# Recurrence chain: four state buffers and output gating moved out of the per-chunk step

A Trainium2 kernel in raw Bass, reviewed for correctness before it was run.

## The reference

~~~python
import numpy as np
import jax
import jax.numpy as jnp
def _softmax(x, axis=-1):
    return jax.nn.softmax(x, axis=axis)
def _gelu(x):
    return jax.nn.gelu(x, approximate=True)
def _silu(x):
    return jax.nn.silu(x)
def _sigmoid(x):
    return jax.nn.sigmoid(x)
def _layernorm(x, axis=-1, eps=1e-05):
    m = jnp.mean(x, axis=axis, keepdims=True)
    v = jnp.var(x, axis=axis, keepdims=True)
    return (x - m) / jnp.sqrt(v + eps)
def _scatter_add(tgt, idx, src, axis=0):
    return tgt.at[idx].add(src)
def _segment_sum(src, seg, n):
    return jax.ops.segment_sum(src, seg, n)
kernel_name = 'mk_decoder_postln_d1_seqx_r4_5eb078'
def setup_inputs(seed: int=0):
    np.random.seed(seed)
    _w = jnp.asarray
    def _rec_inputs():
        import jax
        import jax.numpy as jnp
        _rk = jax.random.key(seed)
        x = 6.313e-05 + 0.9998 * jax.random.normal(jax.random.fold_in(_rk, 1), (4, 1024, 256), jnp.float32)
        _lenS = 1024 - jax.random.randint(jax.random.fold_in(_rk, 7), (4,), 0, max(1, 1024 // 4) + 1, jnp.int32)
        _lenS2 = 154 - jax.random.randint(jax.random.fold_in(_rk, 8), (4,), 0, max(1, 154 // 4) + 1, jnp.int32)
        _ctx_1024P = jax.random.normal(jax.random.fold_in(_rk, 11), (4, 16, 256), jnp.float32)
        _ctx_1024c = jax.random.dirichlet(jax.random.fold_in(_rk, 511), 0.3 * jnp.ones((16,), jnp.float32), (4, 154))
        _ctx_1024t = jnp.einsum('bsk,bkd->bsd', _ctx_1024c, _ctx_1024P)
        _ctx_1024t = _ctx_1024t * jax.lax.rsqrt(jnp.mean(jnp.square(_ctx_1024t)) + 1e-12) * 0.953939
        ctx_1024 = -0.000214406 + 1.00034 * (_ctx_1024t + 0.3 * jax.random.normal(jax.random.fold_in(_rk, 611), (4, 154, 256), jnp.float32))
        return (x, ctx_1024)
    x, ctx_1024 = _rec_inputs()
    def _L0_attn_setup():
        import jax, jax.numpy as jnp
        import numpy as np
        D_MODEL = 256
        EXPAND = 2
        D_INNER = D_MODEL * EXPAND
        C = 8
        B, T = (4, 512)
        key = jax.random.key(seed)
        ks = jax.random.split(key, 8)
        x = jax.random.normal(ks[0], (B, T, D_MODEL), jnp.float32)
        a = np.log(1.0 / np.exp(np.log(0.999) / C) - 1.0)
        b = np.log(1.0 / np.exp(np.log(0.9) / C) - 1.0)
        omega = (a + (b - a) * jax.random.uniform(ks[1], (1, 1, D_INNER))).astype(jnp.float32)
        s = 0.02
        Win = (jax.random.normal(ks[2], (2 * D_INNER, D_MODEL)) * s).astype(jnp.float32)
        Wl = (jax.random.normal(ks[3], (D_INNER, D_INNER)) * s).astype(jnp.float32)
        bl = jnp.zeros((D_INNER,), jnp.float32)
        Wv = (jax.random.normal(ks[4], (D_INNER, D_INNER)) * s).astype(jnp.float32)
        bv = jnp.zeros((D_INNER,), jnp.float32)
        Wout = (jax.random.normal(ks[5], (D_MODEL, D_INNER)) * s).astype(jnp.float32)
        return dict(x=x, omega=omega, Win=Win, Wl=Wl, bl=bl, Wv=Wv, bv=bv, Wout=Wout)
    _L0_attn_all = _L0_attn_setup()
    _L0_attn_in = {k: v for k, v in _L0_attn_all.items() if k in ('omega', 'Win', 'Wl', 'bl', 'Wv', 'bv', 'Wout')}
    del _L0_attn_all
    def _L0_xattn_setup():
        import jax, jax.numpy as jnp
        import numpy as np
        from jax import lax
        BIG = jnp.float32(1e+30)
        def _pairwise_euclidean(a, b):
            aa = jnp.sum(a * a, axis=-1)[:, None]
            bb = jnp.sum(b * b, axis=-1)[None, :]
            ab = a @ b.T
            return jnp.sqrt(jnp.maximum(aa + bb - 2.0 * ab, 0.0))
        def _dtw_cost(D):
            row0 = jnp.cumsum(D[0])
            def row_step(prev_row, d_row):
                first = d_row[0] + prev_row[0]
                def col_step(left, inp):
                    d_ij, up, diag = inp
                    r = d_ij + jnp.minimum(jnp.minimum(up, left), diag)
                    return (r, r)
                _, rest = lax.scan(col_step, first, (d_row[1:], prev_row[1:], prev_row[:-1]))
                row = jnp.concatenate([first[None], rest])
                return (row, row)
            _, rows = lax.scan(row_step, row0, D[1:])
            return jnp.concatenate([row0[None], rows], axis=0)
        def _backtrack(R, T1, T2):
            L = T1 + T2 - 1
            def step(carry, _):
                i, j, done = carry
                valid = jnp.logical_not(done)
                cd = jnp.where((i > 0) & (j > 0), R[jnp.maximum(i - 1, 0), jnp.maximum(j - 1, 0)], BIG)
                cu = jnp.where(i > 0, R[jnp.maximum(i - 1, 0), j], BIG)
                cl = jnp.where(j > 0, R[i, jnp.maximum(j - 1, 0)], BIG)
                choice = jnp.argmin(jnp.stack([cd, cu, cl]))
                ni = jnp.where(choice <= 1, i - 1, i)
                nj = jnp.where((choice == 0) | (choice == 2), j - 1, j)
                at_origin = (i == 0) & (j == 0)
                ni = jnp.where(at_origin, 0, ni)
                nj = jnp.where(at_origin, 0, nj)
                return ((ni, nj, done | at_origin), (i, j, valid))
            init = (jnp.int32(T1 - 1), jnp.int32(T2 - 1), jnp.bool_(False))
            _, (i_idx, j_idx, valid) = lax.scan(step, init, None, length=L)
            return (i_idx, j_idx, valid)
        def _align_one(small, large):
            T_small, d = small.shape
            T_large = large.shape[0]
            D = _pairwise_euclidean(small, large)
            R = _dtw_cost(D)
            i_idx, j_idx, valid = _backtrack(R, T_small, T_large)
            contrib = small[i_idx] * valid[:, None].astype(small.dtype)
            expanded = jnp.zeros((T_large, d), dtype=small.dtype).at[j_idx].add(contrib)
            return expanded
        key = jax.random.key(seed)
        k1, k2 = jax.random.split(key)
        teacher = jax.random.normal(k1, (16, 100, 256), dtype=jnp.float32)
        student = jax.random.normal(k2, (16, 150, 256), dtype=jnp.float32)
        return {'teacher_features': teacher, 'student_features': student}
    _L0_xattn_all = _L0_xattn_setup()
    _L0_xattn_in = {k: v for k, v in _L0_xattn_all.items() if k in ()}
    del _L0_xattn_all
    def _L0_ffn_setup():
        import jax, jax.numpy as jnp
        import numpy as np
        B, N, D = (4, 512, 256)
        SPARSITY = 0.01
        key = jax.random.key(seed)
        k1, k2, k3 = jax.random.split(key, 3)
        x = jax.random.normal(k1, (B, N, D), dtype=jnp.float32)
        spatial = jax.random.normal(k2, (D, D), dtype=jnp.float32) * 0.02
        freq = jnp.fft.fft(spatial, axis=-1)
        k = int(D * SPARSITY)
        mag = jnp.abs(freq)
        kth = jax.lax.top_k(mag, k)[0][:, -1:]
        w_sparse = jnp.where(mag >= kth, freq, 0.0 + 0j)
        bias = jax.random.normal(k3, (D,), dtype=jnp.float32) * 0.01
        return {'x': x, 'w_freq_real': jnp.real(w_sparse).astype(jnp.float32), 'w_freq_imag': jnp.imag(w_sparse).astype(jnp.float32), 'bias': bias}
    _L0_ffn_all = _L0_ffn_setup()
    _L0_ffn_in = {k: v for k, v in _L0_ffn_all.items() if k in ('w_freq_real', 'w_freq_imag', 'bias')}
    del _L0_ffn_all
    return {'x': x, 'ctx_1024': ctx_1024, 'L0_attn_omega': _L0_attn_in['omega'], 'L0_attn_Win': _L0_attn_in['Win'], 'L0_attn_Wl': _L0_attn_in['Wl'], 'L0_attn_bl': _L0_attn_in['bl'], 'L0_attn_Wv': _L0_attn_in['Wv'], 'L0_attn_bv': _L0_attn_in['bv'], 'L0_attn_Wout': _L0_attn_in['Wout'], 'L0_ffn_w_freq_real': _L0_ffn_in['w_freq_real'], 'L0_ffn_w_freq_imag': _L0_ffn_in['w_freq_imag'], 'L0_ffn_bias': _L0_ffn_in['bias']}
def reference(x, ctx_1024, L0_attn_omega, L0_attn_Win, L0_attn_Wl, L0_attn_bl, L0_attn_Wv, L0_attn_bv, L0_attn_Wout, L0_ffn_w_freq_real, L0_ffn_w_freq_imag, L0_ffn_bias):
    import jax
    import jax.numpy as jnp
    def _L0_attn_ref(x, omega, Win, Wl, bl, Wv, bv, Wout):
        import jax, jax.numpy as jnp
        import numpy as np
        D_MODEL = 256
        EXPAND = 2
        D_INNER = D_MODEL * EXPAND
        C = 8
        B, T = (4, 512)
        xz = jnp.einsum('btd,ed->bte', x, Win)
        xi, z = jnp.split(xz, 2, axis=-1)
        log_lam = -C * jax.nn.softplus(omega) * jax.nn.sigmoid(jnp.einsum('bti,ji->btj', xi, Wl) + bl)
        lam = jnp.exp(log_lam)
        v = jnp.einsum('bti,ji->btj', xi, Wv) + bv
        h0 = xi[:, 0]
        def step(h_prev, inp):
            x_t, v_t, lam_t = inp
            vh = jnp.sum(v_t * h_prev, axis=-1, keepdims=True)
            vv = jnp.sum(v_t * v_t, axis=-1, keepdims=True)
            Qh = h_prev - 2.0 * v_t * (vh / vv)
            h = lam_t * Qh + (1.0 - lam_t) * x_t
            return (h, h)
        xs = (jnp.swapaxes(xi[:, 1:], 0, 1), jnp.swapaxes(v[:, 1:], 0, 1), jnp.swapaxes(lam[:, 1:], 0, 1))
        _, hs = jax.lax.scan(step, h0, xs)
        h = jnp.concatenate([h0[:, None], jnp.swapaxes(hs, 0, 1)], axis=1)
        return jnp.einsum('bti,di->btd', jax.nn.silu(z) * h, Wout)
    def _L0_xattn_ref(teacher_features, student_features):
        import jax, jax.numpy as jnp
        import numpy as np
        from jax import lax
        BIG = jnp.float32(1e+30)
        def _pairwise_euclidean(a, b):
            aa = jnp.sum(a * a, axis=-1)[:, None]
            bb = jnp.sum(b * b, axis=-1)[None, :]
            ab = a @ b.T
            return jnp.sqrt(jnp.maximum(aa + bb - 2.0 * ab, 0.0))
        def _dtw_cost(D):
            row0 = jnp.cumsum(D[0])
            def row_step(prev_row, d_row):
                first = d_row[0] + prev_row[0]
                def col_step(left, inp):
                    d_ij, up, diag = inp
                    r = d_ij + jnp.minimum(jnp.minimum(up, left), diag)
                    return (r, r)
                _, rest = lax.scan(col_step, first, (d_row[1:], prev_row[1:], prev_row[:-1]))
                row = jnp.concatenate([first[None], rest])
                return (row, row)
            _, rows = lax.scan(row_step, row0, D[1:])
            return jnp.concatenate([row0[None], rows], axis=0)
        def _backtrack(R, T1, T2):
            L = T1 + T2 - 1
            def step(carry, _):
                i, j, done = carry
                valid = jnp.logical_not(done)
                cd = jnp.where((i > 0) & (j > 0), R[jnp.maximum(i - 1, 0), jnp.maximum(j - 1, 0)], BIG)
                cu = jnp.where(i > 0, R[jnp.maximum(i - 1, 0), j], BIG)
                cl = jnp.where(j > 0, R[i, jnp.maximum(j - 1, 0)], BIG)
                choice = jnp.argmin(jnp.stack([cd, cu, cl]))
                ni = jnp.where(choice <= 1, i - 1, i)
                nj = jnp.where((choice == 0) | (choice == 2), j - 1, j)
                at_origin = (i == 0) & (j == 0)
                ni = jnp.where(at_origin, 0, ni)
                nj = jnp.where(at_origin, 0, nj)
                return ((ni, nj, done | at_origin), (i, j, valid))
            init = (jnp.int32(T1 - 1), jnp.int32(T2 - 1), jnp.bool_(False))
            _, (i_idx, j_idx, valid) = lax.scan(step, init, None, length=L)
            return (i_idx, j_idx, valid)
        def _align_one(small, large):
            T_small, d = small.shape
            T_large = large.shape[0]
            D = _pairwise_euclidean(small, large)
            R = _dtw_cost(D)
            i_idx, j_idx, valid = _backtrack(R, T_small, T_large)
            contrib = small[i_idx] * valid[:, None].astype(small.dtype)
            expanded = jnp.zeros((T_large, d), dtype=small.dtype).at[j_idx].add(contrib)
            return expanded
        return jax.vmap(_align_one)(teacher_features, student_features)
    def _L0_ffn_ref(x, w_freq_real, w_freq_imag, bias):
        import jax, jax.numpy as jnp
        import numpy as np
        B, N, D = (4, 512, 256)
        SPARSITY = 0.01
        w = jax.lax.complex(w_freq_real, w_freq_imag)
        x_freq = jnp.fft.fft(x, axis=-1)
        y_freq = jnp.einsum('bnd,do->bno', x_freq, w)
        y = jnp.real(jnp.fft.ifft(y_freq, axis=-1))
        return y + bias
    x = _layernorm(x + _L0_attn_ref(x, L0_attn_omega, L0_attn_Win, L0_attn_Wl, L0_attn_bl, L0_attn_Wv, L0_attn_bv, L0_attn_Wout), axis=-1)
    x = _layernorm(x + _L0_xattn_ref(ctx_1024, x), axis=-1)
    x = _layernorm(x + _L0_ffn_ref(x, L0_ffn_w_freq_real, L0_ffn_w_freq_imag, L0_ffn_bias), axis=-1)
    return x
_drawn_inputs = setup_inputs
def setup_inputs(seed=0):
    import zlib
    import numpy as np
    out = dict(_drawn_inputs(seed))
    spreads = {'L0_attn_bl': (0.0, 0.8), 'L0_attn_bv': (0.0, 0.8)}
    factors = {'L0_attn_omega': 8.0,
     'L0_attn_Win': 7.808,
     'L0_attn_Wl': 8.0,
     'L0_attn_Wv': 8.0,
     'L0_attn_Wout': 7.904,
     'L0_ffn_bias': 6.94}
    for name, (base, spread) in spreads.items():
        noise = np.random.default_rng([zlib.crc32(name.encode()), seed]).standard_normal(out[name].shape)
        drawn = base * np.exp(spread * noise) if base else spread * noise
        out[name] = jnp.asarray(drawn.astype(out[name].dtype))
    for name, factor in factors.items():
        out[name] = (out[name] * factor).astype(out[name].dtype)
    return out
~~~

## The kernel before

This version passed the check below.

Parts that the change does not touch are left out, as marked.

~~~python
import math
from contextlib import ExitStack
import concourse.bass as bass
from concourse import mybir
ALU = mybir.AluOpType
ACT = mybir.ActivationFunctionType
AX = mybir.AxisListType
F32 = mybir.dt.float32
BF16 = mybir.dt.bfloat16
I32 = mybir.dt.int32
P = 128
B, T, D = 4, 1024, 256
DI = 512
KD = D // P
CT = DI // P
L = 32
NCH = 4
GT = L * NCH
NG = T // GT
CB = CT * B
SEG = NCH * CB
NTOK = B * GT
L1 = L + 1
LEVELS = (2, 4, 8, 16)
SAFE = math.exp(40.0)
TSTART = 10
TOPS = TSTART + 3 * (len(LEVELS) - 1) + 2 + B
def recurrence_block(nc, dram, HG, cst):
    with ExitStack() as ctx:
        def sb(name, shape, dt=F32):
            return ctx.enter_context(nc.sbuf_tensor(name, shape, dt))
        def sem(name):
            return ctx.enter_context(nc.semaphore(name))
        bank = [ctx.enter_context(nc.psum_tensor(f"bank{i}", [P, 512], F32)) for i in range(8)]
        PJ = bank[0:4]
        GR, TI, CQ, CP = bank[4:8]
        win_t = sb("win_t", [P, KD, 2 * DI])
        wc = sb("wc", [P, 2, KD, DI])
        bias = cst["bias"]
        tri = cst["tri"]
        xT = sb("xT", [P, 2, KD, B, GT])
        lam = [sb(f"lam{i}", [P, SEG, L1]) for i in range(2)]
        S = sb("S", [P, SEG, L1])
        V = [sb(f"V{i}", [P, SEG, L]) for i in range(2)]
        X = [sb(f"X{i}", [P, SEG, L]) for i in range(2)]
        U = [sb(f"U{i}", [P, SEG, L]) for i in range(2)]
        KB = sb("KB", [P, SEG, 2, L])
        keep = sb("keep", [P, CB, L1])
        sz = sb("sz", [P, 2, NTOK])
        E = sb("E", [P, CB, L1])
        H = [sb(f"H{i}", [P, CB, L1]) for i in range(2)]
        gm = sb("gm", [P, NCH, 2, L])
        vc = sb("vc", [P, NCH, 2])
        negc = [sb(f"negc{i}", [P, NCH]) for i in range(2)]
        w = [sb(f"w{i}", [P, NCH]) for i in range(2)]
        N = sb("N", [P, NCH, L])
        Tm = sb("Tm", [P, NCH, L])
        St = sb("St", [P, NCH, L])
        Ym = sb("Ym", [P, NCH, L])
        Sd = [sb(f"Sd{i}", [P, NCH, B, L]) for i in range(2)]
        qs = sb("qs", [P, 1])
        idle = sb("idle", [P, L], BF16)
        rng = sb("rng", [P, NG])
        sp = sb("sp", [P, 8, CT])
        slope = cst["slope"]
        HGf = HG[:, :, :, :].rearrange("p c b t -> p (c b t)")
        wlv = HGf[:, 0:2 * CT * DI].rearrange("p (w i j) -> p w i j", w=2, i=CT)
        win_x = HGf[:, 2 * CT * DI:2 * CT * DI + CT * D].rearrange("p (i d) -> p i d", i=CT)
        ld = {k: sem("ld_" + k) for k in ("in", "w", "small", "x0", "x1")}
        s_const, s_wc, s_wce, s_slope = sem("s_const"), sem("s_wc"), sem("s_wce"), sem("s_slope")
        pe = {k: sem("pe_" + k) for k in "lzvx"}
        ev = {k: sem("ev_" + k) for k in "lvxz"}
        act_sz = sem("act_sz")
        s_fix = sem("s_fix")
        s_scan, s_gex, s_lam, s_ginv = sem("s_scan"), sem("s_gex"), sem("s_lam"), sem("s_ginv")
        s_u, s_kb, s_nb, s_a, s_rng = sem("s_u"), sem("s_kb"), sem("s_nb"), sem("s_a"), sem("s_rng")
        pe_gram, s_t, pe_y, act_y, pe_t = sem("pe_gram"), sem("s_t"), sem("pe_y"), sem("act_y"), sem("pe_t")
        pe_q, s_qs, pe_p, s_e, s_h, s_g = sem("pe_q"), sem("s_qs"), sem("pe_p"), sem("s_e"), sem("s_h"), sem("s_g")
        s_flag = sem("s_flag")
        def seg(t, n, c):
            return t[:, :, :].rearrange("p (n c b) l -> p c b n l", n=NCH, c=CT)[:, c]
        block = ctx.enter_context(nc.Block())
        @block.sync
        def _(sp_):
            def load_x(g, par):
                for k in range(KD):
                    sp_.dma_start(xT[:, par, k], dram["x_t"][k][:, :, bass.ds(g * GT, GT)]).then_inc(ld[f"x{par}"], 16)
            sp_.dma_start(win_t[:, :, :], dram["win_t"].rearrange("(k p) n -> p k n", p=P)).then_inc(ld["in"], 16)
            load_x(0, 0)
            sp_.dma_start(win_x, dram["win"][0:DI, :].rearrange("(i p) d -> p i d", p=P)).then_inc(ld["w"], 16)
            sp_.dma_start(wlv, dram["wlv_t"].rearrange("w (i p) j -> p w i j", p=P)).then_inc(ld["w"], 16)
            sp_.dma_start(bias[:, :, :], dram["bias"]).then_inc(ld["small"], 16)
            for k in ("tri", "eye", "quad", "last"):
                sp_.dma_start(cst[k][:], dram[k]).then_inc(ld["small"], 16)
            load_x(1, 1)
            with sp_.Fori(1, NG // 2) as pair:
                for par in range(2):
                    sp_.wait_ge(pe["x"], (pair * 2 + (par - 1)) * CT)
                    load_x(pair * 2 + par, par)
        def group_loop(eng, body):
            body(-1, 1, False, True, True)
            with eng.Fori(0, NG // 2 - 1) as pair:
                body(pair * 2, 0, True, True, True)
                body(pair * 2 + 1, 1, True, True, True)
            body(NG - 2, 0, True, True, False)
            body(NG - 1, 1, True, False, False)
        @block.tensor
        def _(te):
            def multiply(kind, par, c, k):
                if kind in "lv":
                    lhs = wc[:, 0 if kind == "l" else 1, k, c * P:(c + 1) * P]
                else:
                    o = DI * (kind == "z") + c * P
                    lhs = win_t[:, k, o:o + P]
                return te.matmul(PJ[c][:, :], lhs, xT[:, par, k, :, :], start=(k == 0), stop=(k == KD - 1))
            def project(kind, G, par, c, halves=(0, 1)):
                if halves == (1,):
                    multiply(kind, par, c, 1).then_inc(pe[kind], 1)
                    return
                before = {"l": ("z", 0), "v": ("l", 0), "x": ("v", 0), "z": ("x", 1)}[kind]
                if not (kind == "z" and isinstance(G, int) and G == 0):
                    te.wait_ge(ev[before[0]], CT * (G - before[1]) + c + 1)
                if kind == "z" and c == 0:
                    te.wait_ge(ld[f"x{par}"], (G - par + 2) * (8 * KD))
                multiply(kind, par, c, 0)
                if halves == (0, 1):
                    multiply(kind, par, c, 1).then_inc(pe[kind], 1)
            def gram(G, par):
                te.wait_ge(s_kb, 2 * (G + 1))
                te.wait_ge(s_u, G + 1)
                for n in range(NCH):
                    for c in range(CT):
                        for b in range(B):
                            s = (n * CT + c) * B + b
                            last = te.matmul(GR[L * b:L * b + L, 2 * L * n:2 * L * (n + 1)], U[par][:, s, :],
                                             KB[:, s, :, :], start=(c == 0), stop=(c == CT - 1))
                last.then_inc(pe_gram, 1)
            def carry():
                te.matmul(TI[0:L, 2 * P:2 * P + 1], idle[:, 0:L], idle[:, 0:1], start=True, stop=True)
            def level_y(G, lv):
                te.wait_ge(s_t, TOPS * G + TSTART + 3 * lv)
                carry()
                for n in range(NCH):
                    for b in range(B):
                        q = slice(L * b, L * b + L)
                        last = te.matmul(TI[q, L * n:L * n + L], N[q, n, :], St[q, n, :], start=True, stop=True)
                last.then_inc(pe_y, 1)
            def level_t(G, lv):
                te.wait_ge(act_y, len(LEVELS) * G + lv + 1)
                carry()
                for n in range(NCH):
                    for b in range(B):
                        q = slice(L * b, L * b + L)
                        last = te.matmul(TI[q, P + L * n:P + L * n + L], Ym[q, n, :], Tm[q, n, :], start=True, stop=True)
                last.then_inc(pe_t, 1)
            def chain_q(g, par, n):
                te.wait_ge(s_h, NCH * g + n + 1)
                h0 = H[(n + 1) % 2]
                for c in range(CT):
                    for b in range(B):
                        last = te.matmul(CQ[L * b:L * b + L, 0:1], U[par][:, (n * CT + c) * B + b, :],
                                         h0[:, c * B + b, L:L1], start=(c == 0), stop=(c == CT - 1))
                last.then_inc(pe_q, 1)
            def chain_p(g, par, n):
                te.wait_ge(s_qs, NCH * g + n + 1)
                te.matmul(CP[:, 0:P], qs[:, 0:1].broadcast_to([P, P]), Sd[par][:, n, :, :],
                          start=True, stop=True).then_inc(pe_p, 1)
            te.wait_ge(ld["in"], 16)
            for c in range(CT):
                project("z", 0, 0, c)
            te.wait_ge(ld["w"], 32)
            for j in range(2):
                for m in range(KD):
                    for i in range(CT):
                        last = te.matmul(bank[4 + 2 * j + m][:, :], win_x[:, i, m * P:(m + 1) * P], wlv[:, j, i, :],
                                         start=(i == 0), stop=(i == CT - 1))
                    last.then_inc(s_wc, 1)
            te.wait_ge(s_wce, 4)
            te.wait_ge(s_const, 9)
            for c in range(CT):
                project("l", 0, 0, c)
            def body(g, par, chain, do_vx, do_zl):
                nxt = 1 - par
                if chain:
                    chain_q(g, par, 0)
                if do_vx:
                    project("v", g + 1, nxt, 0)
                if chain:
                    chain_p(g, par, 0)
                if do_vx:
                    for c in range(1, CT):
                        project("v", g + 1, nxt, c)
                if chain:
                    chain_q(g, par, 1)
                if do_vx:
                    project("x", g + 1, nxt, 0)
                if chain:
                    chain_p(g, par, 1)
                if do_vx:
                    for c in range(1, CT):
                        project("x", g + 1, nxt, c)
                if chain:
                    chain_q(g, par, 2)
                if do_zl:
                    project("z", g + 2, par, 0)
                if chain:
                    chain_p(g, par, 2)
                if do_zl:
                    project("z", g + 2, par, 1)
                    project("z", g + 2, par, 2)
                if do_vx:
                    gram(g + 1, nxt)
                if chain:
                    chain_q(g, par, 3)
# ... lines 215 to 231 left out
        def _(act):
# ... lines 233 to 236 left out
            def bank_view(c):
                return PJ[c][:, :].rearrange("p (b n l) -> p b n l", b=B, n=NCH)
            def evac_z(G, c):
                act.wait_ge(pe["z"], CT * G + c + 1)
# ... lines 241 to 243 left out
            def evac_l(G, par, c):
                act.wait_ge(pe["l"], CT * G + c + 1)
                act.activation(seg(lam[par], 0, c)[:, :, :, 1:L1], bank_view(c), ACT.Sigmoid,
                               bias=bias[:, 0, c:c + 1]).then_inc(ev["l"], 1)
            def evac_y(G, lv):
# ... lines 249 to 259 left out
            def body(g, par, chain, do_vx, do_zl):
                nxt = 1 - par
                G = g + 1
                if do_vx:
                    if chain:
                        act.wait_ge(s_h, NCH * g + 1)
                    act.wait_ge(s_scan, NCH * (G + 1))
                    for c in range(CT):
                        act.activation(seg(U[nxt], 0, c), seg(S, 0, c)[:, :, :, 0:L], ACT.Exp,
# ... lines 269 to 277 left out
                    for c in range(CT):
                        lc = seg(lam[nxt], 0, c)[:, :, :, 1:L1]
                        act.activation(lc, lc, ACT.Exp, scale=slope[:, 0, c:c + 1]).then_inc(s_lam, 1)
                    for c in range(CT):
# ... lines 282 to 286 left out
                for lv in range(len(LEVELS)):
                    if do_vx:
                        evac_y(G, lv)
                    if do_zl:
                        if chain and lv == 0:
                            act.wait_ge(s_h, NCH * (g + 1) + 1)
                        evac_l(g + 2, par, lv)
            group_loop(act, body)
        @block.vector
        def _(dve):
# ... lines 297 to 306 left out
            dve.tensor_tensor(sp[:, 0], om, sp[:, 4], ALU.max).then_inc(s_slope, 1)
            dve.wait_ge(s_slope, 3)
            dve.tensor_scalar(sp[:, 2], sp[:, 1], 1.0, None, ALU.add).then_inc(s_slope, 1)
            dve.wait_ge(s_slope, 5)
            steps = [
                lambda: dve.tensor_scalar(sp[:, 4], sp[:, 2], 1.0, None, ALU.subtract),
                lambda: dve.tensor_scalar(sp[:, 5], sp[:, 4], 0.0, None, ALU.is_equal),
                lambda: dve.tensor_tensor(sp[:, 4], sp[:, 4], sp[:, 5], ALU.add),
                lambda: dve.reciprocal(sp[:, 6], sp[:, 4]),
                lambda: dve.tensor_tensor(sp[:, 3], sp[:, 3], sp[:, 6], ALU.mult),
                lambda: dve.tensor_tensor(sp[:, 3], sp[:, 3], sp[:, 5], ALU.add),
                lambda: dve.tensor_tensor(sp[:, 3], sp[:, 3], sp[:, 1], ALU.mult),
                lambda: dve.scalar_tensor_tensor(sp[:, 7], om, 0.0, sp[:, 3], ALU.max, ALU.add),
                lambda: dve.tensor_scalar(slope[:, 0], sp[:, 7], -8.0, None, ALU.mult),
                lambda: dve.tensor_scalar(slope[:, 1], sp[:, 7], 8.0, None, ALU.mult),
            ]
            for i, f in enumerate(steps):
                f().then_inc(s_slope, 1)
                dve.wait_ge(s_slope, 6 + i)
            def mul_z(G, c):
                dve.wait_ge(act_sz, CT * G + c + 1)
                out = HG[:, c, :, bass.ds(G * GT, GT)]
                dve.tensor_tensor(out, PJ[c][:, :].rearrange("p (b t) -> p b t", b=B),
                                  sz[:, c % 2, :].rearrange("p (b t) -> p b t", b=B), ALU.mult).then_inc(ev["z"], 1)
            def flat(t, n):
                return t[:, n * CB:(n + 1) * CB, :].rearrange("p s l -> p (s l)")
            def prefix(G, par):
                dve.wait_ge(ev["l"], CT * (G + 1))
                if isinstance(G, int) and G == 0:
                    dve.memset(lam[par][:, 0:CB, 1:2], 0.0).then_inc(s_fix, 1)
                    dve.wait_ge(s_fix, 1)
                else:
                    dve.wait_ge(s_ginv, CT * G)
                for n in range(NCH):
                    dve.tensor_tensor_scan(flat(S, n), keep[:, :, :].rearrange("p s l -> p (s l)"), flat(lam[par], n),
                                           0.0, ALU.mult, ALU.add).then_inc(s_scan, 1)
            def make_u(G, par):
                dve.wait_ge(ev["v"], CT * (G + 1))
                if isinstance(G, int) and G == 0:
                    dve.memset(V[par][:, 0:CB, 0:1], 0.0).then_inc(s_fix, 1)
                    dve.wait_ge(s_fix, 2)
                dve.wait_ge(s_gex, CT * (G + 1))
                dve.tensor_tensor(U[par][:, :, :], U[par][:, :, :], V[par][:, :, :], ALU.mult).then_inc(s_u, 1)
            def make_k(G, par):
                dve.wait_ge(s_ginv, CT * (G + 1))
                if not (isinstance(G, int) and G == 0):
                    dve.wait_ge(pe_gram, G)
                dve.tensor_tensor(KB[:, :, 0, :], V[par][:, :, :], S[:, :, 0:L], ALU.mult).then_inc(s_kb, 1)
                dve.tensor_reduce(rng[:, bass.ds(G, 1)], S[:, :, L], AX.X, ALU.max).then_inc(s_rng, 1)
            def make_a(G, par):
                dve.wait_ge(s_lam, CT * (G + 1))
                dve.wait_ge(s_kb, 2 * G + 1)
                dve.tensor_tensor(V[par][:, :, :], V[par][:, :, :], lam[par][:, :, 1:L1], ALU.mult).then_inc(s_a, 1)
            def make_b(G, par):
                dve.wait_ge(ev["x"], CT * (G + 1))
                if isinstance(G, int) and G == 0:
                    dve.tensor_copy(H[1][:, :, L], X[0][:, 0:CB, 0]).then_inc(s_h, 1)
                    dve.wait_ge(s_h, 1)
                dve.wait_ge(s_lam, CT * (G + 1))
                dve.scalar_tensor_tensor(X[par][:, :, :], lam[par][:, :, 1:L1], 1.0, X[par][:, :, :],
                                         ALU.subtract, ALU.mult).then_inc(s_nb, 1)
            def make_kb(G, par):
                dve.wait_ge(s_nb, G + 1)
                dve.tensor_tensor(KB[:, :, 1, :], X[par][:, :, :], S[:, :, 1:L1], ALU.mult).then_inc(s_kb, 1)
            def mask(k):
                return tri[:, k, :].unsqueeze(1).broadcast_to([P, NCH, L])
            def t_start(G, par):
                base = TOPS * G
                dve.wait_ge(pe_gram, G + 1)
                A = GR[:, 0:2 * L * NCH].rearrange("p (n two l) -> p n two l", n=NCH, two=2)
                both = tri[:, 0:2, :].unsqueeze(1).broadcast_to([P, NCH, 2, L])
                dve.tensor_tensor(gm[:, :, :, :], A, both, ALU.mult).then_inc(s_t, 1)
                dve.wait_ge(s_t, base + 1)
                dve.tensor_reduce(vc[:, :, :], gm[:, :, :, :], AX.X, ALU.add).then_inc(s_t, 1)
                dve.wait_ge(s_t, base + 2)
                if isinstance(G, int) and G == 0:
                    for b in range(B):
                        dve.memset(vc[L * b:L * b + 1, 0, 0:1], 1.0).then_inc(s_fix, 1)
                    dve.wait_ge(s_fix, 2 + B)
                dve.reciprocal(w[par][:, :], vc[:, :, 0]).then_inc(s_t, 1)
                dve.wait_ge(s_t, base + 3)
                dve.tensor_scalar(w[par][:, :], w[par][:, :], -2.0, None, ALU.mult).then_inc(s_t, 1)
                dve.tensor_copy(negc[par][:, :], vc[:, :, 1]).then_inc(s_t, 1)
                dve.tensor_tensor(N[:, :, :], A[:, :, 0, :], mask(1), ALU.mult).then_inc(s_t, 1)
                dve.wait_ge(s_t, base + 6)
                dve.tensor_tensor(N[:, :, :], N[:, :, :], w[par][:, :].unsqueeze(2).broadcast_to([P, NCH, L]),
                                  ALU.mult).then_inc(s_t, 1)
                dve.wait_ge(s_t, base + 7)
                dve.tensor_tensor(Tm[:, :, :], N[:, :, :], mask(2), ALU.mult).then_inc(s_t, 1)
                dve.wait_ge(s_t, base + 8)
                dve.tensor_tensor(Tm[:, :, :], Tm[:, :, :], mask(0), ALU.add).then_inc(s_t, 1)
                dve.wait_ge(s_t, base + 9)
                dve.transpose(St[:, :, :], Tm[:, :, :]).then_inc(s_t, 1)
                dve.wait_ge(s_t, base + 10)
            def level(G, par, lv):
                base = TOPS * G + TSTART + 3 * lv
                dve.wait_ge(pe_t, len(LEVELS) * G + lv + 1)
                R = TI[:, P:2 * P].rearrange("p (n l) -> p n l", n=NCH)
                dve.tensor_tensor(gm[:, :, 0, :], R, mask(3 + lv), ALU.mult).then_inc(s_t, 1)
                dve.wait_ge(s_t, base + 1)
                dve.tensor_tensor(Tm[:, :, :], Tm[:, :, :], gm[:, :, 0, :], ALU.add).then_inc(s_t, 1)
                dve.wait_ge(s_t, base + 2)
                if lv < len(LEVELS) - 1:
                    dve.transpose(St[:, :, :], Tm[:, :, :]).then_inc(s_t, 1)
                    dve.wait_ge(s_t, base + 3)
                else:
                    for b in range(B):
                        q = slice(L * b, L * b + L)
                        dve.transpose(Sd[par][q, :, b, :], Tm[q, :, :]).then_inc(s_t, 1)
                    dve.wait_ge(s_t, base + 2 + B)
            def chain_start(g, par, n):
                q = NCH * g + n
                h0 = H[(n + 1) % 2]
                dve.tensor_copy(E[:, :, 0:1], h0[:, :, L:L1]).then_inc(s_e, 1)
                dve.wait_ge(pe_q, q + 1)
                dve.tensor_scalar(qs[:, 0:1], CQ[:, 0:1], negc[par][:, n:n + 1], w[par][:, n:n + 1],
                                  ALU.subtract, ALU.mult).then_inc(s_qs, 1)
            def chain_end(g, par, n):
                q = NCH * g + n
                h1 = H[n % 2]
                s0 = n * CB
                dve.wait_ge(pe_p, q + 1)
                p_all = CP[:, 0:P].rearrange("p (b l) -> p b l", b=B).unsqueeze(1).broadcast_to([P, CT, B, L])
                dve.tensor_tensor(E[:, :, 1:L1].rearrange("p (c b) l -> p c b l", c=CT),
                                  V[par][:, s0:s0 + CB, :].rearrange("p (c b) l -> p c b l", c=CT), p_all,
                                  ALU.mult).then_inc(s_e, 1)
                dve.wait_ge(s_e, 3 * q + 2)
                dve.tensor_tensor(E[:, :, 1:L1], E[:, :, 1:L1], X[par][:, s0:s0 + CB, :], ALU.subtract).then_inc(s_e, 1)
                dve.wait_ge(s_e, 3 * q + 3)
                dve.tensor_tensor_scan(h1[:, :, :].rearrange("p s l -> p (s l)"), flat(lam[par], n),
                                       E[:, :, :].rearrange("p s l -> p (s l)"), 0.0, ALU.mult, ALU.add).then_inc(s_h, 1)
                dve.wait_ge(s_h, q + 2)
                t0 = L * n
                hg = HG[:, :, :, bass.ds(g * GT + t0, L)].rearrange("p c b t -> p (c b) t")
                dve.tensor_tensor(hg, hg, h1[:, :, 1:L1], ALU.mult).then_inc(s_g, 1)
                dve.wait_ge(s_g, q + 1)
            dve.wait_ge(s_wc, 4)
            for c in range(CT):
                mul_z(0, c)
            def body(g, par, do_chain, do_vx, do_zl):
                nxt = 1 - par
                if do_chain:
                    chain_start(g, par, 0)
                if do_vx:
                    prefix(g + 1, nxt)
                if do_chain:
                    chain_end(g, par, 0)
                    chain_start(g, par, 1)
                if do_vx:
                    make_u(g + 1, nxt)
                if do_chain:
                    chain_end(g, par, 1)
                if do_vx:
                    make_k(g + 1, nxt)
                if do_chain:
                    chain_start(g, par, 2)
                if do_vx:
                    make_b(g + 1, nxt)
                if do_chain:
                    chain_end(g, par, 2)
                if do_vx:
                    make_kb(g + 1, nxt)
                if do_zl:
                    mul_z(g + 2, 0)
                    mul_z(g + 2, 1)
                if do_vx:
                    make_a(g + 1, nxt)
                if do_chain:
                    chain_start(g, par, 3)
                if do_vx:
                    t_start(g + 1, nxt)
                if do_chain:
                    chain_end(g, par, 3)
                if do_zl:
                    mul_z(g + 2, 2)
                    mul_z(g + 2, 3)
                if do_vx:
                    for lv in range(len(LEVELS)):
                        level(g + 1, nxt, lv)
            group_loop(dve, body)
            dve.wait_ge(s_rng, NG)
            dve.tensor_reduce(rng[:, 0:1], rng[:, :], AX.X, ALU.max).then_inc(s_flag, 1)
            dve.wait_ge(s_flag, 1)
            dve.tensor_scalar(rng[:, 1:2], rng[:, 0:1], SAFE, 0.0, ALU.is_le, ALU.is_equal).then_inc(s_flag, 1)
            dve.wait_ge(s_flag, 3)
            dve.tensor_scalar(cst["flag"][:, :], CQ[0:1, 1:2], 1.0, None, ALU.min).then_inc(s_flag, 1)
def general_recurrence_block(nc, dram, HG, cst):
    with ExitStack() as ctx:
        def sb(name, shape, dt=F32):
            return ctx.enter_context(nc.sbuf_tensor(name, shape, dt))
        def sem(name):
            return ctx.enter_context(nc.semaphore(name))
        bank = [ctx.enter_context(nc.psum_tensor(f"g_bank{i}", [P, 512], F32)) for i in range(8)]
        PJ, PC, SUM = bank[0:4], bank[4:6], bank[6]
        win_t = sb("g_win_t", [P, KD, 2 * DI])
        win_x = sb("g_win_x", [P, CT, D])
        wlv = sb("g_wlv", [P, 2, CT, DI])
        wc = sb("g_wc", [P, 2, KD, DI])
        xg = sb("g_x", [P, KD, B, GT])
        lam = sb("g_lam", [P, CB, GT])
        v = sb("g_v", [P, CB, GT])
        xi = sb("g_xi", [P, CB, GT])
        ones = sb("g_ones", [P, P])
        h = sb("g_h", [P, CB])
        pr = sb("g_pr", [P, 2, CB])
        sm = sb("g_sm", [P, 2, B])
        co = sb("g_co", [P, B])
        u = sb("g_u", [P, CB])
        s = {k: sem("g_" + k) for k in ("w", "x", "wc", "wce", "init", "pj", "sig", "ev", "lam", "evz", "fix", "nb",
                                        "pr", "sum", "step", "done")}
        SOPS = 8
        block = ctx.enter_context(nc.Block())
        def when_flagged(eng, program):
            value = eng.value_load(cst["flag"][0:1, 0:1], min_val=0, max_val=1)
            with eng.If(value):
                program()
        def groups(eng, body):
            body(0, True)
            with eng.Fori(1, NG) as g:
                body(g, False)
        @block.sync
        def _(sp):
            def program():
                sp.dma_start(wlv[:], dram["wlv_t"].rearrange("w (i p) j -> p w i j", p=P)).then_inc(s["w"], 16)
                sp.dma_start(win_x[:], dram["win"][0:DI, :].rearrange("(i p) d -> p i d", p=P)).then_inc(s["w"], 16)
                sp.dma_start(win_t[:], dram["win_t"].rearrange("(k p) n -> p k n", p=P)).then_inc(s["w"], 16)
                def body(g, first):
                    if not first:
                        sp.wait_ge(s["pj"], 4 * CT * g)
                    for k in range(KD):
# ... lines 537 to 541 left out
        def _(te):
            def program():
# ... lines 544 to 552 left out
                def body(g, first):
# ... lines 554 to 572 left out
                    with te.Fori(0, GT) as t:
                        te.wait_ge(s["pr"], (g * GT + t) * 2 + 2)
                        te.matmul(SUM[:, 0:2 * CB], ones[:, :], pr[:, :, :], start=True, stop=True).then_inc(s["sum"], 1)
                groups(te, body)
            when_flagged(te, program)
# ... lines 578 to 603 left out
        def _(dve):
            def program():
# ... lines 606 to 608 left out
                def body(g, first):
# ... lines 610 to 621 left out
                    with dve.Fori(0, GT) as t:
# ... lines 623 to 629 left out
                        dve.wait_ge(s["sum"], k + 1)
                        dve.tensor_reduce(sm[:, :, :], SUM[:, 0:2 * CB].rearrange("p (two c b) -> p two b c", two=2, c=CT),
                                          AX.X, ALU.add).then_inc(s["step"], 1)
                        dve.wait_ge(s["step"], k * SOPS + 1)
# ... lines 634 to 654 left out
NI = T // P
NT = B * NI
SR = 154
LANES = 32
CW = T // LANES
STEPS = SR + LANES - 1
PAD = LANES - 1
PITCH = SR + 2 * PAD
REC = CW + 1
DREC = REC + 1
CHUNK = 4
NCK = -(-STEPS // CHUNK)
BIG = 1e30
EPS = 1e-5
# ... lines 669 to 672 left out
def project_and_distance_block(nc, dram, HG, X1, Zd, cst):
    with ExitStack() as ctx:
        def sb(name, shape, dt=F32):
            return ctx.enter_context(nc.sbuf_tensor(name, shape, dt))
        def sem(name):
            return ctx.enter_context(nc.semaphore(name))
        bank = [ctx.enter_context(nc.psum_tensor(f"b_bank{i}", [P, 512], F32)) for i in range(8)]
        PO, PT, PD, PA, PB = bank[0:2], bank[2:4], bank[4:6], bank[6], bank[7]
# ... lines 681 to 683 left out
        AA = sb("AA", [P, SR])
# ... lines 685 to 701 left out
        LAG_T, LAG_D, LAG_Z = 3, 7, 8
# ... lines 703 to 837 left out
def alignment_block(nc, dram, HG, Zd, PTa, PTb, Cs, Mf, cst):
    with ExitStack() as ctx:
        def sb(name, shape, dt=F32):
            return ctx.enter_context(nc.sbuf_tensor(name, shape, dt))
        def sem(name):
            return ctx.enter_context(nc.semaphore(name))
# ... lines 844 to 847 left out
        R = HGf[:, Rof:Rof + (STEPS + 1) * REC].rearrange("p (k j) -> p k j", j=REC)
        edge = sb("edge", [P, 1])
        back = sb("back", [P, 1], BF16)
        PR = 2 * CW
        one_left = sb("one_left", [P, STEPS, PR], BF16)
        up_diag = sb("up_diag", [P, STEPS, PR], BF16)
        G = [sb(f"G{i}", [P, PR], BF16) for i in range(2)]
# ... lines 855 to 863 left out
        bank = [ctx.enter_context(nc.psum_tensor(f"c_bank{i}", [P, 512], F32)) for i in range(4)]
        tb = [ctx.enter_context(nc.psum_tensor(f"c_tb{i}", [P, 8, P], BF16)) for i in range(4)]
        ld_f, ld_c = sem("c_ld_f"), sem("c_ld_c")
        s_fill, s_eye, pe_r, s_pr = (sem("c_" + k) for k in ("fill", "eye", "pe_r", "pr"))
        s_init, s_skew, s_min, s_row, s_edge = (sem("c_" + k) for k in ("init", "skew", "min", "row", "edge"))
        s_ch, s_bw, s_g, s_back, s_path = (sem("c_" + k) for k in ("ch", "bw", "g", "back", "path"))
        s_zq, pe_z, s_pt, s_split, pe_m, s_m, s_cz = (sem("c_" + k) for k in ("zq", "pe_z", "pt", "split", "pe_m", "m", "cz"))
        block = ctx.enter_context(nc.Block())
        REM = SR - P
# ... lines 873 to 957 left out
        def _(dve):
# ... lines 959 to 1032 left out
            for n in range(STEPS):
                k = STEPS - 1 - n
                g = G[n % 2]
                if n >= 1:
                    dve.wait_ge(s_path, n)
                    on = Pk[:, k + 1, :].rearrange("p (j two) -> p j two", two=2)[:, :, 0:1].broadcast_to([P, CW, 2])
                    dve.tensor_tensor(g[:, :].rearrange("p (j two) -> p j two", two=2),
                                      up_diag[:, k + 1, :].rearrange("p (j two) -> p j two", two=2), on,
                                      ALU.mult).then_inc(s_g, 1)
                    dve.stream_shuffle(back[:, :], Pk[:, k + 1, PR - 1:PR], shift).then_inc(s_back, 1)
                    if (k + 1) % CHUNK == 0:
                        unskew((k + 1) // CHUNK)
                    dve.wait_ge(s_back, n)
                    dve.wait_ge(s_g, n)
                dve.tensor_tensor_scan(Pk[:, k, :], one_left[:, k, :], g[:, :], back[:, 0:1],
                                       ALU.mult, ALU.add).then_inc(s_path, 1)
# ... lines 1049 to 1051 left out
def output_block(nc, dram, X1, PTa, PTb, Cs, Mf, cst):
    REM = SR - P
    with ExitStack() as ctx:
        def sb(name, shape, dt=F32):
            return ctx.enter_context(nc.sbuf_tensor(name, shape, dt))
        def sem(name):
            return ctx.enter_context(nc.semaphore(name))
        bank = [ctx.enter_context(nc.psum_tensor(f"d_bank{i}", [P, 512], F32)) for i in range(8)]
        PA, PT, PF = bank[0:2], bank[2:4], bank[4:8]
# ... lines 1061 to 1071 left out
        LAG_T, LAG_F, LAG_Y = 3, 5, 6
# ... lines 1073 to 1169 left out
def build_program(nc, dram):
    with ExitStack() as ctx:
        HG = ctx.enter_context(nc.sbuf_tensor("HG", [P, CT, B, T], F32))
        cst = {"tri": ctx.enter_context(nc.sbuf_tensor("tri", [P, 8, L], F32)),
               "eye": ctx.enter_context(nc.sbuf_tensor("eye", [P, P], F32)),
               "quad": ctx.enter_context(nc.sbuf_tensor("quad", [P, 4], F32)),
               "last": ctx.enter_context(nc.sbuf_tensor("last", [P, 1], F32)),
               "bias": ctx.enter_context(nc.sbuf_tensor("bias", [P, 3, CT], F32)),
               "slope": ctx.enter_context(nc.sbuf_tensor("slope", [P, 2, CT], F32)),
               "flag": ctx.enter_context(nc.sbuf_tensor("flag", [1, 1], I32)),
               "eps": ctx.enter_context(nc.sbuf_tensor("eps", [P, 1], F32))}
        recurrence_block(nc, dram, HG, cst)
        general_recurrence_block(nc, dram, HG, cst)
        X1 = ctx.enter_context(nc.sbuf_tensor("x_all", [P, NT, D], F32))
        Zd = ctx.enter_context(nc.sbuf_tensor("Zd", [P, LANES, PITCH], F32))
        project_and_distance_block(nc, dram, HG, X1, Zd, cst)
        PTa = ctx.enter_context(nc.sbuf_tensor("PTa", [P, B, T], BF16))
        PTb = ctx.enter_context(nc.sbuf_tensor("PTb", [P, B, T], BF16))
        Cs = ctx.enter_context(nc.sbuf_tensor("Cs", [P, 2, 3, B, D], BF16))
        Mf = ctx.enter_context(nc.sbuf_tensor("Mf", [P, KD, D], F32))
        alignment_block(nc, dram, HG, Zd, PTa, PTb, Cs, Mf, cst)
        output_block(nc, dram, X1, PTa, PTb, Cs, Mf, cst)
def constant_tables():
# ... lines 1193 to 1201 left out
    return np.ascontiguousarray(np.tile(tri, (B, 1, 1)))
# ... lines 1203 to 1215 left out
def kernel(x, ctx_1024, L0_attn_omega, L0_attn_Win, L0_attn_Wl, L0_attn_bl, L0_attn_Wv, L0_attn_bv, L0_attn_Wout,
# ... lines 1217 to 1241 left out
    for name, a in arrays.items():
        a = np.ascontiguousarray(a)
        ins["in_" + name] = a
        dram[name] = nc.dram_tensor("in_" + name, a.shape, mybir.dt.from_np(a.dtype), kind="ExternalInput").ap()
    dram["out"] = nc.dram_tensor("out_y", (B * T, D), F32, kind="ExternalOutput").ap()
# ... lines 1247 to 1250 left out
~~~

## The change

The recurrence runs as a serial chain of four chunks per group, and each chunk's step also multiplied its states into `HG`, so the gating sat on the chain's critical path. This version gives every chunk its own state buffer `H[n]` and splits the gating into `gate(g, n)`. Chunks 0 to 2 are gated together before chunk 3 starts, and chunk 3 after its own scan. One `s_g` wait per group then closes the gating before the buffers are reused.

~~~diff
--- before.py
+++ after.py
@@ -47,9 +47,9 @@
         KB = sb("KB", [P, SEG, 2, L])
         keep = sb("keep", [P, CB, L1])
         sz = sb("sz", [P, 2, NTOK])
         E = sb("E", [P, CB, L1])
-        H = [sb(f"H{i}", [P, CB, L1]) for i in range(2)]
+        H = [sb(f"H{i}", [P, CB, L1]) for i in range(NCH)]
         gm = sb("gm", [P, NCH, 2, L])
         vc = sb("vc", [P, NCH, 2])
         negc = [sb(f"negc{i}", [P, NCH]) for i in range(2)]
         w = [sb(f"w{i}", [P, NCH]) for i in range(2)]
@@ -154,9 +154,9 @@
                         last = te.matmul(TI[q, P + L * n:P + L * n + L], Ym[q, n, :], Tm[q, n, :], start=True, stop=True)
                 last.then_inc(pe_t, 1)
             def chain_q(g, par, n):
                 te.wait_ge(s_h, NCH * g + n + 1)
-                h0 = H[(n + 1) % 2]
+                h0 = H[n - 1]
                 for c in range(CT):
                     for b in range(B):
                         last = te.matmul(CQ[L * b:L * b + L, 0:1], U[par][:, (n * CT + c) * B + b, :],
                                          h0[:, c * B + b, L:L1], start=(c == 0), stop=(c == CT - 1))
@@ -359,9 +359,9 @@
                 dve.tensor_tensor(V[par][:, :, :], V[par][:, :, :], lam[par][:, :, 1:L1], ALU.mult).then_inc(s_a, 1)
             def make_b(G, par):
                 dve.wait_ge(ev["x"], CT * (G + 1))
                 if isinstance(G, int) and G == 0:
-                    dve.tensor_copy(H[1][:, :, L], X[0][:, 0:CB, 0]).then_inc(s_h, 1)
+                    dve.tensor_copy(H[NCH - 1][:, :, L], X[0][:, 0:CB, 0]).then_inc(s_h, 1)
                     dve.wait_ge(s_h, 1)
                 dve.wait_ge(s_lam, CT * (G + 1))
                 dve.scalar_tensor_tensor(X[par][:, :, :], lam[par][:, :, 1:L1], 1.0, X[par][:, :, :],
                                          ALU.subtract, ALU.mult).then_inc(s_nb, 1)
@@ -415,16 +415,16 @@
                         dve.transpose(Sd[par][q, :, b, :], Tm[q, :, :]).then_inc(s_t, 1)
                     dve.wait_ge(s_t, base + 2 + B)
             def chain_start(g, par, n):
                 q = NCH * g + n
-                h0 = H[(n + 1) % 2]
+                h0 = H[n - 1]
                 dve.tensor_copy(E[:, :, 0:1], h0[:, :, L:L1]).then_inc(s_e, 1)
                 dve.wait_ge(pe_q, q + 1)
                 dve.tensor_scalar(qs[:, 0:1], CQ[:, 0:1], negc[par][:, n:n + 1], w[par][:, n:n + 1],
                                   ALU.subtract, ALU.mult).then_inc(s_qs, 1)
             def chain_end(g, par, n):
                 q = NCH * g + n
-                h1 = H[n % 2]
+                h1 = H[n]
                 s0 = n * CB
                 dve.wait_ge(pe_p, q + 1)
                 p_all = CP[:, 0:P].rearrange("p (b l) -> p b l", b=B).unsqueeze(1).broadcast_to([P, CT, B, L])
                 dve.tensor_tensor(E[:, :, 1:L1].rearrange("p (c b) l -> p c b l", c=CT),
@@ -434,13 +434,15 @@
                 dve.tensor_tensor(E[:, :, 1:L1], E[:, :, 1:L1], X[par][:, s0:s0 + CB, :], ALU.subtract).then_inc(s_e, 1)
                 dve.wait_ge(s_e, 3 * q + 3)
                 dve.tensor_tensor_scan(h1[:, :, :].rearrange("p s l -> p (s l)"), flat(lam[par], n),
                                        E[:, :, :].rearrange("p s l -> p (s l)"), 0.0, ALU.mult, ALU.add).then_inc(s_h, 1)
+            def gate(g, n):
+                q = NCH * g + n
                 dve.wait_ge(s_h, q + 2)
+                h1 = H[n]
                 t0 = L * n
                 hg = HG[:, :, :, bass.ds(g * GT + t0, L)].rearrange("p c b t -> p (c b) t")
                 dve.tensor_tensor(hg, hg, h1[:, :, 1:L1], ALU.mult).then_inc(s_g, 1)
-                dve.wait_ge(s_g, q + 1)
             dve.wait_ge(s_wc, 4)
             for c in range(CT):
                 mul_z(0, c)
             def body(g, par, do_chain, do_vx, do_zl):
@@ -471,13 +473,18 @@
                     mul_z(g + 2, 1)
                 if do_vx:
                     make_a(g + 1, nxt)
                 if do_chain:
+                    for n in range(NCH - 1):
+                        gate(g, n)
+                if do_chain:
                     chain_start(g, par, 3)
                 if do_vx:
                     t_start(g + 1, nxt)
                 if do_chain:
                     chain_end(g, par, 3)
+                    gate(g, 3)
+                    dve.wait_ge(s_g, NCH * (g + 1))
                 if do_zl:
                     mul_z(g + 2, 2)
                     mul_z(g + 2, 3)
                 if do_vx:
~~~

## The check

The check is the build for the chip, then a run in the instruction-level simulator with its race detector on. The run must end, and the outputs must be finite and agree with the reference within bounds. The ways it can end:

A. it passes
B. a data race: two accesses to the same memory (SBUF, PSUM or DRAM) that nothing orders, a PSUM bank conflict among them
C. a semaphore race: a wait that different increments can meet, or an increment or clear that is not ordered with a wait and can change what the wait sees
D. deadlock or hang: instructions wait on each other for ever, whether the build finds the cycle, the simulator stops, or the run times out
E. NaN or inf turns up in an output or on the way
F. wrong values: finite, but they differ from the reference by more than the check allows
G. a read of memory that was never written or still holds another tile's data, or an access out of bounds
H. the build refuses the kernel: no space, an operand or instruction that the hardware rules do not allow, or a check of the builder such as low-precision accumulation
I. the chip stops the program with an error

## The review, before the run

**Handover between chunks on VectorE (least trust).** The old `chain_end` finished with the scan into `h1`, `dve.wait_ge(s_h, q + 2)`, the gate multiply and `dve.wait_ge(s_g, q + 1)`. The `s_h` wait served two purposes: it protected the gate, and it also protected the next `chain_start`. It now exists only in `gate`, and `chain_end` ends on the scan's `.then_inc(s_h, 1)`.

In `body`, `chain_end(g, par, 0)` is followed at once by `chain_start(g, par, 1)`. Its first instruction is `dve.tensor_copy(E[:, :, 0:1], h0[:, :, L:L1])` with `h0 = H[0]`. For g = 0, the scan of q = 0 raises `s_h` from 1 to 2, and nothing on the vector queue waits for 2 before that copy. Two hazards follow:
- The copy reads column `L` of `H[0]`, the last column of each segment that the scan writes (read after write).
- The copy overwrites `E[:, :, 0:1]`, which the same scan reads as its input (write after read).

`dve.wait_ge(pe_q, q + 1)` would order both, because `chain_q` waits `s_h >= NCH * g + n + 1`. It stands after the copy, so it protects only `qs` and the later writes of `E[:, :, 1:L1]`.

Chunk 1 to chunk 2 has the same gap. `make_k` lies between, but its waits (`s_ginv`, `pe_gram`) do not follow from chunk 1's scan. In the last group `do_vx` is False and nothing lies between. Chunk 3 is safe, since `gate(g, 2)` waits `s_h >= NCH * g + 4`. Chunk 0 is safe, since `gate(g, 3)` waits before the next group.

Program order on VectorE does not close this. The Trainium skill's VectorE page says that the drain between vector instructions does not make a same-engine read-after-write safe without a semaphore. The passing kernel follows that rule throughout: `dve.wait_ge(s_e, 3 * q + 2)`, `dve.wait_ge(s_t, base + 1)`, and `dve.wait_ge(s_path, n)` in the tight path loop. It waits for write-after-read as well, as with `s_kb` in `make_a`. If the simulator runs the queue in order the numbers may still be right, but a race detector should report the pair.

**Checked and found safe**
- Indices: `H[n - 1]` at n = 0 is `H[3]`. `make_b` seeds it through `H[NCH - 1]`, and chunk 3 of the previous group writes it later.
- `s_h` counts: one seed plus one per scan, so scan q gives q + 2. The waits in `gate`, `chain_q` and ScalarE still match.
- `s_g` counts: four gates per group, so `NCH * (g + 1)` is exact. That wait orders the gate reads of `H[n]` before the next group's scans and drains the last group before the block ends.
- `H` against TensorE: `chain_q` reads `H[n - 1]`, and the next write to it comes after a `pe_q` wait covering that read.
- `E[:, :, 1:L1]`: its rewrite follows `pe_p`, which follows `s_qs`, `pe_q` and `s_h`, so it is ordered after the earlier scan.
- `s_e` counts: still three per chunk, and the copy is covered before the next scan by 3q + 2 and 3q + 3.
- `HG`: the four gates touch disjoint 32-column ranges. `mul_z(g + 2, …)` writes another group's columns.
- Deadlock: each wait in `gate` is on a scan already issued, and no other engine waits on `s_g` in the code shown.
- Space: two more buffers of 16·33·4 = 2112 bytes. The block totals about 207,000 bytes per partition with `HG` and constants, against about 212,992 usable.
- PSUM and numerics: bank use, groups, dtypes and arithmetic order are unchanged.

The only doubt is whether the detector treats consecutive vector instructions as unordered. The density of same-engine waits in the passing version says it does.

Chances: A 7%, B 87%, C 1%, D 1%, E 0.5%, F 2%, G 0.5%, H 1%, I 0%.

Forecast: B.

## The result

The version failed with a data race.

~~~text
RaceCondition: Single-core race (core 0)
READ(H0) without proper synchronization with prior op WRITE(H0) which is DVE instruction #81, but this READ is only synchronized with DVE instructions through #80.
Prior Instruction I-2026 : DVE TensorScalarPtr wait:S[s_e]>=R[DVE_tmp_2023] out=[dt.float32@H0_set:[[528, 128], [1, 528]]] in=[dt.float32@lam0_set:[[2112, 128], [1, 528]], 0, dt.float32@E_set:[[528, 128], [1, 528]]] op0=AluOpType.mult reverse0=False op1=AluOpType.add reverse1=False apply_transpose=False is_tensor_scalar_addr=False is_scalar_tensor_tensor=True is_tensor_tensor_scan=True negate_second_output=False  update:S[s_h]++1
Current Instruction I-2027 : DVE TensorCopy out=[dt.float32@E_set:[[528, 128], [33, 16]]] in=[dt.float32@H0_set+32:[[528, 128], [33, 16]]]  update:S[s_e]++1
~~~

## The repair

A later version passed the same check. Against the failing version:

~~~diff
--- before.py
+++ after.py
@@ -411,18 +411,19 @@
                     dve.wait_ge(s_t, base + 3)
                 else:
                     for b in range(B):
                         q = slice(L * b, L * b + L)
                         dve.transpose(Sd[par][q, :, b, :], Tm[q, :, :]).then_inc(s_t, 1)
                     dve.wait_ge(s_t, base + 2 + B)
             def chain_start(g, par, n):
                 q = NCH * g + n
                 h0 = H[n - 1]
+                dve.wait_ge(s_h, q + 1)
                 dve.tensor_copy(E[:, :, 0:1], h0[:, :, L:L1]).then_inc(s_e, 1)
                 dve.wait_ge(pe_q, q + 1)
                 dve.tensor_scalar(qs[:, 0:1], CQ[:, 0:1], negc[par][:, n:n + 1], w[par][:, n:n + 1],
                                   ALU.subtract, ALU.mult).then_inc(s_qs, 1)
             def chain_end(g, par, n):
                 q = NCH * g + n
                 h1 = H[n]
                 s0 = n * CB
                 dve.wait_ge(pe_p, q + 1)
~~~

## Why

**The fault.** The change took `dve.wait_ge(s_h, q + 2)` off the end of `chain_end` and placed it in `gate`. `chain_end` now stops at the scan, with `.then_inc(s_h, 1)` as its last act. The wait had guarded more than the gate multiply. It also ordered the scan before the first instruction of the next `chain_start`, `dve.tensor_copy(E[:, :, 0:1], h0[:, :, L:L1])`, which reads the last column of each segment the scan has just written.

**The order of events.** In `body`, `chain_end(g, par, 0)` is followed directly by `chain_start(g, par, 1)`:

1. VectorE waits for `s_e` to reach 3q + 3 and issues the scan into `H[0]`.
2. VectorE issues the copy from `h0 = H[n - 1]`, which is `H[0]` at n = 1, with no wait in between.
3. Only then comes `dve.wait_ge(pe_q, q + 1)`. That wait would have carried the order through `chain_q`, which waits on `s_h`, but it stands after the copy.

**The message matches this pair.**
- The prior instruction is a tensor-tensor scan that writes all of `H0_set` (528 = 16 × 33 elements) from `lam0_set` at offset 0. That is par 0 and n = 0. Its `s_e` wait compares with a register, which fits the group loop's body.
- The current instruction reads `H0_set+32` as `[33, 16]`, that is, column `L` = 32 of each of the 16 segments. It writes `E_set` as `[33, 16]`, and it carries no wait of its own.
- "only synchronized with DVE instructions through #80" says that the last confirmed instruction is the one before the scan, #81. That fits the `s_e` wait, which confirms the subtract issued just before the scan.

The same gap left a second hazard that the message does not name: the copy overwrites `E[:, :, 0:1]` while the scan may still read `E` as its input. Chunk 1 to chunk 2 has the gap too. `make_k` lies between them when `do_vx` is true, and nothing does in the last group.

**The repair.** Its single added line is `dve.wait_ge(s_h, q + 1)`, ahead of the copy in `chain_start`. There is one seed increment in `make_b` and one per scan, so after scans 0 to q − 1 `s_h` stands at q + 1. The value is exactly the completion of the previous chunk's scan.

- For n = 1 and n = 2 the wait is what was missing.
- For n = 3 it repeats what `gate(g, 2)` already waits for: NCH·g + 2 + 2 = 4g + 4, and q + 1 = 4g + 4.
- For n = 0 with g > 0 it repeats the wait in `gate(g - 1, 3)`, which is 4g + 1. For g = 0 it repeats the seed wait in `make_b`.

It cannot deadlock, because each scan it waits for, or the seed copy for the first chunk, was issued earlier on the same queue. It is a cure: the copy is now issued only after the scan has completed, which closes the read of `H` and the overwrite of `E` together. The four `H` buffers and the delayed gates are kept, and the version passed the same check.

**Not settled.** The run stopped at the first race. It does not show whether the `E` overlap or the chunk 1 to chunk 2 pair would have been reported next, nor what values the unrepaired version would have produced.

## On a chip

Harm is possible, though not run: the Trainium skill's VectorE page reports that with no semaphore between two consecutive vector instructions, a `tensor_copy` of the tail of a tile just written reads stale columns. Here the copy's last element is the scan's very last output, so at least the final segment's carry into the next chunk is at risk. The page measured bf16 columns and does not name a scan as the writer, and it says that one intervening vector instruction removes the effect, so chunk 1 to chunk 2 may escape wherever `make_k` runs between them.

## The review in hindsight

The review was right on letter, place and mechanism. The deciding step was asking what else the moved wait had protected ("The `s_h` wait served two purposes"). It then walked `body` to the next instruction on the queue and noticed that `dve.wait_ge(pe_q, q + 1)` "stands after the copy".

It named the H[0] pair that the tool printed, and the two transitions that other waits already covered, chunk 3 and chunk 0. The repair's wait value agrees with its `s_h` count, in which scan q brings the semaphore to q + 2. Its one stated doubt, whether the detector treats consecutive vector instructions as unordered, was answered by the run. No real flaw shows.

## What to carry to other kernels

When a wait moves along with the work it stood beside, list every later instruction that relied on it, not only the one it travels with. Check the next instruction on the same engine that reads the producer's output or overwrites its input. On VectorE, program order does not count as order for a read after a write: the checker rejected it here, and the Trainium skill reports stale reads without a semaphore. A wait that would give the order helps only if it stands before the dependent instruction.
